# A change to a kernel

A Trainium2 kernel in Tile for eight cores. Each change is traced through the code before it is run; then its result is given, and at the end why.

## The kernel

This version passes the check below.

~~~python
import numpy as np
import ml_dtypes
from concourse import mybir, bass, libnrt
import concourse.tile as tile
dt = mybir.dt
AF = mybir.ActivationFunctionType
ALU = mybir.AluOpType
BF = dt.bfloat16
F32 = dt.float32
AX = mybir.AxisListType
KS = [[0, 1, 2, 18, 19, 0], [3, 4, 5, 15, 16, 17], [6, 7, 8, 12, 13, 14], [8, 9, 10, 10, 11, 12]]
HOME = {}
for _b in range(4):
    for _s in range(6):
        HOME.setdefault(KS[_b][_s], (_b, _s))
WCOLS = list(range(0, 34)) + list(range(94, 128))
NW = 68
NX = 192
def _xc(slot):
    return 32 * slot - (10 if slot > 2 else 0)
def input_shard_spec():
    return {"x": (("core_a", "core_b", "hbm"), None, None, None)}
def _to_rank0(arm):
    rank = arm.logical % 8
    phys = libnrt.logical_to_physical_core_id(arm.logical - rank, arm.node_id_4, trn_type="TRN2")
    mask = libnrt.get_dma_mask_from_physical(arm.pa.phys, phys)
    pa = libnrt.PhysicalAddress.from_phys(phys)
    return rank, phys, mask, pa.rid, pa.pnc
def _reflect(d):
    P = np.zeros((128, 128))
    for a in range(128):
        s = a + d
        s = -s if s < 0 else (254 - s if s > 127 else s)
        P[a, s] = 1
    return P
def _blur(n):
    g = np.exp(-0.5 * np.arange(-4, 5, dtype=np.float64) ** 2)
    g /= g.sum()
    B = np.zeros((n, n))
    for a in range(n):
        for t in range(9):
            B[a, min(max(a + t - 4, 0), n - 1)] += g[t]
    return B
def _consts():
    bf = lambda a: np.ascontiguousarray(a).astype(ml_dtypes.bfloat16)
    f32 = lambda a: np.ascontiguousarray(a).astype(np.float32)
    om = 2 * np.pi / 128
    k = np.arange(20)
    h = np.arange(128)
    al = om * np.outer(k, h + 0.5) + np.pi / 4
    be = om * np.outer(k, h + 0.5)
    A = np.stack([np.stack([np.cos(al) @ _reflect(i - 1), np.sin(al) @ _reflect(i - 1)]) for i in range(3)])
    A = A.transpose(1, 2, 0, 3).reshape(120, 128).T.reshape(64, 2 * 120)
    c1 = np.concatenate([np.concatenate([A, A], 0), np.zeros((128, 16))], 1)
    k2s = np.array(list(range(20)) + [0])
    Bm = np.stack([np.stack([(np.cos(be) @ _reflect(j - 1))[k2s], -(np.sin(be) @ _reflect(j - 1))[k2s]]) for j in range(3)])
    c2 = Bm.transpose(3, 1, 0, 2).reshape(128, 126)
    rep = np.zeros((128, 96))
    rep[0:32] = np.tile(np.eye(32), (1, 3))
    eye3 = np.zeros((128, 32))
    eye3[0:96] = np.tile(np.eye(32), (3, 1))
    blobA = np.concatenate([c2, rep, eye3], 1)
    sc = 2 * np.cos(om * (k[:, None] + k[None]) / 2 + np.pi / 4) * 0.5 / 16384
    cs = np.zeros((4, 32, NX))
    for b in range(4):
        for sl in range(6):
            cs[b, :, _xc(sl) : _xc(sl) + 21] = sc[KS[b][sl]][k2s]
    cs = cs.reshape(128, NX)
    maskg = np.zeros((4, 32, 25))
    for i in range(3):
        for c in range(32):
            maskg[i, c, 3 * (c // 4) + i] = 1
    maskg[1, :, 24] = 1
    blk = np.repeat(np.eye(4), 32, 0)
    blobF = np.concatenate([np.eye(128)[:, 0:72], cs, maskg.reshape(128, 25), blk], 1)
    Bt = _blur(32).T
    Bc = np.zeros((3, 32, 8, 3, 4))
    for g in range(3):
        Bc[g, :, :, g, :] = Bt.reshape(32, 8, 4)
    Bc = Bc.reshape(96, 96)
    Bb = _blur(8).T
    KB = np.zeros((8, 3, 4, 3, 2, 8, 2))
    for g in range(3):
        for a in range(4):
            KB[:, g, a, g, a // 2, :, a % 2] = Bb
    KB = KB.reshape(96, 96)
    mask = (np.abs(np.fft.fftfreq(128)) <= 0.25) * 1.0
    G = _blur(128)
    k21 = np.arange(21)
    a21 = om * np.outer(k21, h)
    cw = (np.cos(a21) @ G.T) * mask
    sw = (np.sin(a21) @ G.T) * mask
    bw = np.zeros((20, 2, 2, NW))
    bw[:, 0, 0] = cw[:20][:, WCOLS]
    bw[:, 0, 1] = -sw[:20][:, WCOLS]
    bw[:, 1, 0] = -sw[1:21][:, WCOLS]
    bw[:, 1, 1] = -cw[1:21][:, WCOLS]
    bw = bw.reshape(20, 4 * NW)
    ch = np.cos(a21) @ G.T
    sh = np.sin(a21) @ G.T
    E = np.zeros((2, 64, 2, 2, 64))
    for i2 in range(2):
        for q, t in enumerate((ch, sh)):
            E[q, 21 * i2 : 21 * i2 + 21, :, i2, :] = t.reshape(21, 64, 2).transpose(0, 2, 1)
    E = E.reshape(128, 256)
    blobB = np.zeros((128, 256 + 192 + 96 + 4 * NW))
    blobB[:, 0:256] = E
    blobB[0:96, 256:352] = Bc
    blobB[0:96, 352:448] = -Bc
    blobB[0:96, 448:544] = KB
    blobB[0:20, 544:] = bw
    return dict(c1=bf(c1), blobA=bf(blobA), blobF=f32(blobF), blobB=bf(blobB))
def kernel(tc, ins, outs):
    nc = tc.nc
    out = outs[0]
    K = {n: nc.inline_tensor(a, name="cst_" + n) for n, a in _consts().items()}
    def load(pool, name, eng, dtype):
        t = pool.tile(list(K[name].shape), dtype, name="t_" + name)
        eng.dma_start(out=t[:], in_=K[name][:, :])
        return t
    def zero(eng, ap):
        eng.memset(ap.bitcast(F32), 0.0)
    with tc.sbuf_pool(name="sb", bufs=1) as sb, tc.psum_pool(name="ps", bufs=1) as ps, tc.manual_schedule():
        def bank(name):
            return ps.tile([128, 512], F32, name=name, tag="bk", bufs=7)
        xt = sb.tile([128, 16, 2, 128], BF, name="xt")
        xsrc = ins["x"][:, :, :, :].flatten().rearrange("(g p f) -> p g f", p=128, f=256)
        XC = ((0, 4), (4, 4), (8, 4), (12, 2), (14, 2))
        def loadx(q, eng):
            p0, np_ = XC[q]
            eng.dma_start(out=xt[:, p0 : p0 + np_].rearrange("p g r w -> p g (r w)"), in_=xsrc[:, p0 : p0 + np_])
        bnp = sb.tile([72, 4], BF, name="bnp")
        def loadbn(n, nm, eng):
            eng.dma_start(out=bnp[:, n : n + 1], in_=ins["L0_conv_bn_" + nm][:].rearrange("(p f) -> p f", f=1))
        loadx(0, nc.sync)
        c1t = load(sb, "c1", nc.scalar, BF)
        loadbn(3, "var", nc.sync)
        loadx(1, nc.scalar)
        loadx(2, nc.sync)
        cwt = sb.tile([72, 32], BF, name="cwt")
        nc.sync.dma_start(out=cwt[:], in_=ins["L0_conv_conv_w"][:, :])
        loadx(3, nc.sync)
        loadx(4, nc.sync)
        blobF = load(sb, "blobF", nc.sync, F32)
        blobA = load(sb, "blobA", nc.sync, BF)
        loadbn(0, "gamma", nc.gpsimd)
        loadbn(2, "mean", nc.gpsimd)
        loadbn(1, "beta", nc.gpsimd)
        lam = sb.tile([32, 3], BF, name="lam")
        nc.gpsimd.dma_start(out=lam[:, 0:1], in_=ins["L0_conv_lamb_l"][:].rearrange("(p f) -> p f", f=1))
        nc.gpsimd.dma_start(out=lam[:, 2:3], in_=ins["L0_conv_inside_all"][:, :, :].rearrange("c a b -> c (a b)"))
        nc.gpsimd.dma_start(out=lam[:, 1:2], in_=ins["L0_conv_lamb_h"][:].rearrange("(p f) -> p f", f=1))
        c1, c2, rep, eye3 = c1t[:], blobA[:, 0:126], blobA[0:32, 126:222], blobA[0:96, 222:254]
        idn, csc, maskg, blkm = blobF[0:72, 0:72], blobF[:, 72:264], blobF[0:96, 264:289], blobF[:, 289:293]
        W = [sb.tile([128, 32, 3, 20], BF, name=f"W{hf}") for hf in range(2)]
        w1 = ins["L1_conv_w1"][:, :, :, :]
        for hf, runs in enumerate((((0, 0, 3), (1, 0, 3), (2, 0, 3), (3, 0, 3)), ((0, 0, 2), (1, 0, 3), (2, 0, 3), (3, 1, 2)))):
            for b, s0, ns in runs:
                k0 = KS[b][3 * hf + s0]
                nc.sync.dma_start(
                    out=W[hf][32 * b : 32 * b + 32, :, s0 : s0 + ns, :].rearrange("p o s k -> p o (s k)"),
                    in_=w1[:, :, k0 : k0 + ns, :].rearrange("i o s k -> i o (s k)"),
                )
        blobB = load(sb, "blobB", nc.sync, BF)
        E, BcT, KB, bw = blobB[:, 0:256], blobB[0:96, 256:448], blobB[0:96, 448:544], blobB[0:20, 544:]
        ones = sb.tile([128, 128], BF, name="ones")
        nc.vector.memset(ones[:], 1.0)
        zz = sb.tile([128, 512], BF, name="zz")
        zero(nc.vector, zz[:])
        dum = sb.tile([1, 1], F32, name="dum")
        nc.vector.memset(dum[:], 0.0)
        VR = [[sb.tile([128, 8, NW], BF, name=f"VR{h}_{r}") for r in range(1, 8)] for h in range(2)]
        def zero_vr(h):
            for r in range(7):
                zero(nc.vector, VR[h][r][:].rearrange("p u w -> p (u w)"))
        zero_vr(0)
        nc.scalar.activation(dum[:], dum[:], AF.Sqrt)
        bnf = sb.tile([72, 2], F32, name="bnf")
        nc.vector.tensor_scalar(bnf[:, 0:1], bnp[:, 3:4], 1e-5, None, ALU.add)
        nc.scalar.activation(bnf[:, 1:2], bnf[:, 0:1], AF.Sqrt)
        sc = sb.tile([72, 2], F32, name="sc")
        nc.vector.reciprocal(sc[:, 0:1], bnf[:, 1:2])
        prod = sb.tile([96, 3, 25], F32, name="prod")
        nc.gpsimd.memset(prod[:], 0.0)
        pooled = sb.tile([33, 96], F32, name="pooled")
        nc.gpsimd.memset(pooled[32:33, :], 1.0)
        T = [sb.tile([20, 16 * 21 + 24], BF, name=f"T{h}") for h in range(2)]
        for h in range(2):
            nc.gpsimd.memset(T[h][:, 0 : 16 * 21 + 1 : 21], 0.0)
            nc.gpsimd.memset(T[h][:, 16 * 21 + 1 :], 0.0)
        NY = 8
        ya = [sb.tile([128, nr, 128], BF, name=f"ya{n}") for n, nr in enumerate((4, 6, 6, 4, 6, 6))]
        ysb = [sb.tile([128, 16, 128], BF, name=f"y{c}") for c in range(NY)]
        def zero_y(y):
            nc.gpsimd.memset(y[:].bitcast(F32)[:, :, 17:47], 0.0)
        for y in ya[0:2]:
            zero_y(y)
        warmup = ps.tile([128, 512], F32, name="warmup", tag="wu", bufs=1)
        def warm(n, w=512):
            for _ in range(n):
                nc.tensor.matmul(warmup[:, 0:w], ones[:], zz[:, 0:w], start=True, stop=True)
        Uf = sb.tile([128, 3840 + 32], BF, name="U")
        zero(nc.vector, Uf[:, 3840:3872])
        U = Uf[:, 0:3840].rearrange("p (c k i m) -> p c k i m", c=2, k=20, i=3)
        warm(5)
        def rows(q, e0, e1):
            p0, np_ = XC[q]
            pu = [bank(f"pu{q}_{i2}") for i2 in range(2)]
            for a in range(np_):
                for r in range(2):
                    for i2 in range(2):
                        sl = slice(64 * i2, 64 * i2 + 64)
                        nc.tensor.matmul(pu[i2][:, 120 * a : 120 * a + 120], xt[sl, p0 + a, r, :], c1[sl, 120 * r : 120 * r + 120], start=r == 0, stop=r == 1)
            for i2, eng in enumerate((e0, e1)):
                m0 = 2 * p0 + i2
                dst = U.rearrange("p c k i m -> p (c k i) m")[:, :, m0 : m0 + 2 * np_ - 1 : 2].rearrange("p f a -> p a f")
                src = pu[i2][:, 0 : 120 * np_].rearrange("p (a f) -> p a f", a=np_)
                if eng is nc.scalar:
                    nc.scalar.copy(dst, src)
                else:
                    eng.tensor_copy(dst, src)
        cw2 = sb.tile([72, 33], F32, name="cw2")
        rows(0, nc.vector, nc.scalar)
        rows(1, nc.vector, nc.scalar)
        nc.gpsimd.tensor_tensor(sc[:, 0:1], sc[:, 0:1], bnp[:, 0:1], ALU.mult)
        nc.gpsimd.tensor_tensor(sc[:, 1:2], sc[:, 0:1], bnp[:, 2:3], ALU.mult)
        nc.gpsimd.tensor_scalar(cw2[:, 0:32], cwt[:], sc[:, 0:1], None, ALU.mult)
        nc.gpsimd.tensor_tensor(cw2[:, 32:33], bnp[:, 1:2], sc[:, 1:2], ALU.subtract)
        rows(2, nc.vector, nc.scalar)
        rows(3, nc.vector, nc.scalar)
        rows(4, nc.scalar, nc.scalar)
        nc.scalar.activation(dum[:], bnf[0:1, 1:2], AF.Tanh)
        cscm = sb.tile([128, NX, 4], F32, name="cscm")
        nc.gpsimd.tensor_tensor(
            cscm[:],
            csc.rearrange("p (x o) -> p x o", o=1).broadcast_to([128, NX, 4]),
            blkm.rearrange("p (o b) -> p o b", o=1).broadcast_to([128, NX, 4]),
            ALU.mult,
        )
        ptb = bank("ptb")
        nc.tensor.transpose(ptb[0:33, 0:72], cw2[:], idn)
        nc.tensor.matmul(ptb[0:96, 72:75], rep, lam[:], start=True, stop=True)
        cwT = sb.tile([33, 72], F32, name="cwT")
        nc.vector.tensor_copy(cwT[:], ptb[0:33, 0:72])
        pv = sb.tile([96, 3], F32, name="pv")
        nc.vector.tensor_copy(pv[:], ptb[0:96, 72:75])
        pm = bank("pm")
        nc.tensor.matmul(pm[0:32, 0:96], U[:, 0, 0, 1, :], ones[:, 0:96], start=True, stop=True)
        c0 = float(np.float32(np.cos(np.pi / 4)).astype(ml_dtypes.bfloat16))
        nc.vector.tensor_scalar(pooled[0:32, :], pm[0:32, 0:96], 1.0 / (16384.0 * c0), None, ALU.mult)
        Zs = sb.tile([96, 20, 3, 21], BF, name="Zs")
        def columns(n):
            Z = bank(f"Z{n}")
            for u in range(5):
                for c in range(2):
                    nc.tensor.matmul(
                        Z[:, 63 * u : 63 * u + 63],
                        Uf[:, 96 * (20 * c + (10 + 5 * n + u) % 20) : 96 * (20 * c + (10 + 5 * n + u) % 20) + 128],
                        c2[:, 63 * c : 63 * c + 63],
                        start=c == 0,
                        stop=c == 1,
                    )
            dst = Zs[:, 5 * n : 5 * n + 5].rearrange("p s j k -> p (s j k)")
            if n == 0:
                nc.vector.tensor_copy(dst, Z[0:96, 0:315])
            else:
                nc.scalar.copy(dst, Z[0:96, 0:315])
        al = sb.tile([96, 3], F32, name="al")
        nc.vector.scalar_tensor_tensor(al[:, 0:1], pv[:, 2:3], 1.0, pv[:, 0:1], ALU.add, ALU.mult)
        ma = sb.tile([96, 24], F32, name="ma")
        nc.vector.tensor_scalar(ma[:], maskg[:, 0:24], al[:, 0:1], None, ALU.mult)
        nc.gpsimd.tensor_scalar(prod[:, 1, 24:25], pv[:, 1:2], 1.0, maskg[:, 24:25], ALU.add, ALU.mult)
        nc.gpsimd.tensor_tensor(al[:, 1:2], pv[:, 2:3], pv[:, 0:1], ALU.mult)
        nc.gpsimd.tensor_scalar(al[:, 2:3], al[:, 1:2], -1.0, maskg[:, 24:25], ALU.mult, ALU.mult)
        Dc = sb.tile([96, 32], BF, name="Dc")
        nc.gpsimd.tensor_scalar(Dc[:], eye3, al[:, 2:3], None, ALU.mult)
        columns(0)
        pf = bank("pf")
        nc.tensor.matmul(pf[0:96, 0:72], pooled[:], cwT[:], start=True, stop=True)
        th = sb.tile([96, 72], F32, name="th")
        nc.scalar.activation(th[:], pf[0:96, 0:72], AF.Tanh)
        columns(1)
        nc.vector.tensor_tensor(
            prod[:, :, 0:24],
            th[:].rearrange("p (x j) -> p j x", j=3),
            ma[:].rearrange("p (o x) -> p o x", o=1).broadcast_to([96, 3, 24]),
            ALU.mult,
        )
        f = sb.tile([96, 3], F32, name="f")
        nc.vector.tensor_reduce(f[:], prod[:], AX.X, ALU.add)
        columns(2)
        D = sb.tile([96, 3, 32], BF, name="D")
        nc.vector.tensor_tensor(
            D[:],
            f[:].rearrange("p (j o) -> p j o", o=1).broadcast_to([96, 3, 32]),
            eye3.rearrange("p (o m) -> p o m", o=1).broadcast_to([96, 3, 32]),
            ALU.mult,
        )
        columns(3)
        warm(2)
        nc.gpsimd.tensor_copy(W[1][0:32, :, 2, :], W[0][0:32, :, 0, :])
        nc.gpsimd.tensor_copy(W[1][96:128, :, 0, :], W[0][96:128, :, 2, :])
        WC = [sb.tile([128, 3, n, 32], BF, name=f"WC{j}") for j, n in enumerate((11, 9))]
        for wc, m0, n in ((WC[0], 0, 11), (WC[1], 11, 9)):
            nc.scalar.copy(wc[:], W[0][:, :, :, m0 : m0 + n].rearrange("p o s k -> p s k o"))
        for y in ya[2:] + ysb[0:6]:
            zero_y(y)
        X = bank("X")
        for runs in (
            ((0, 10, 3), (0, 13, 3), (0, 16, 3), (0, 18, 2)),
            ((3, 8, 3), (3, 5, 3), (3, 2, 3), (2, 0, 1)),
            (None, None, None, (3, 0, 3)),
        ):
            for j in range(3):
                for b, run in enumerate(runs):
                    if run is None:
                        continue
                    s0, z0, ns = run
                    x0 = _xc(s0)
                    o = X[32 * b : 32 * b + 32, x0 : x0 + 32 * ns].rearrange("p (s k) -> p s k", s=ns)[:, :, 0:21]
                    nc.tensor.matmul(o, D[:, j], Zs[:, z0 : z0 + ns, j], start=j == 0, stop=j == 2)
                    if b == 0 and j == 1:
                        nc.tensor.matmul(o[:, 10 - z0, 0:21:20], Dc[:], Zs[:, 10, 1, 0:21:20], start=False, stop=False)
        warm(1)
        S = [sb.tile([128, 6, n, 4], BF, name=f"S{n}") for n in (11, 10)]
        def scale(dst, x0, ns, n):
            xs = X[:, x0 : x0 + 32 * ns].rearrange("p (s k o) -> p s k o", s=ns, o=1)[:, :, 0:n]
            cs = cscm[:, x0 : x0 + 32 * ns, :].rearrange("p (s k) b -> p s k b", s=ns)[:, :, 0:n]
            nc.vector.tensor_tensor(dst, xs.broadcast_to([128, ns, n, 4]), cs, ALU.mult)
        scale(S[0][:], 0, 6, 11)
        scale(S[1][:, 0:3], 11, 3, 10)
        scale(S[1][:, 3:6], 86, 3, 10)
        P = [bank(f"P{hf}") for hf in range(2)]
        Pv = [P[hf][0:96, 0:168].rearrange("p (l s b) -> p l s b", l=21, s=2) for hf in range(2)]
        AB = sb.tile([96, 2, 42, 4], BF, name="AB")
        n = 0
        for part, hf in ((0, 0), (1, 0), (0, 1), (1, 1)):
            w = 11 - part
            for u in range(w):
                m = u + ((11, 0)[hf] if part else (0, 10)[hf])
                for cg in range(3):
                    s = 5 - cg if hf else cg
                    i0 = w * s + u
                    rhs = S[part][:, s, u, :]
                    rhs = bass.AP(rhs.tensor, rhs.offset, [list(rhs.ap[0]), [4 * (6 * w - 1 - 2 * i0), 2], [1, 4]])
                    if hf:
                        wt = W[1][:, :, s - 3, m % 20]
                    elif m % 20 < 11:
                        wt = WC[0][:, s, m % 20, :]
                    else:
                        wt = WC[1][:, s, m - 11, :]
                    nc.tensor.matmul(Pv[hf][32 * cg : 32 * cg + 32, m], wt, rhs, start=True, stop=True)
                n += 1
                if n in (2, 5, 8, 14, 26, 32):
                    nc.tensor.matmul(warmup[96:128, :], ones[:, 0:32], zz[:], start=True, stop=True)
            if part:
                dst = AB[:, :, 21 * hf : 21 * hf + 21].rearrange("p s l b -> p l s b")
                if hf == 0:
                    nc.scalar.copy(dst, Pv[hf])
                else:
                    nc.vector.tensor_copy(dst, Pv[hf])
        zero_vr(1)
        pb = bank("pb")
        pbv = pb[0:96, 0:168].rearrange("p (l b) -> p l b", b=4)
        nc.tensor.matmul(pbv, BcT[:, 0:96], AB[:, 1], start=True, stop=False)
        nc.tensor.matmul(pbv, BcT[:, 0:96], AB[:, 1, ::-1, :], start=False, stop=False)
        nc.tensor.matmul(pbv, BcT[:, 0:96], AB[:, 0], start=False, stop=False)
        nc.tensor.matmul(pbv, BcT[:, 96:192], AB[:, 0, ::-1, :], start=False, stop=True)
        G0 = sb.tile([96, 168], BF, name="G0")
        nc.scalar.copy(G0[:], pb[0:96, 0:168])
        warm(4)
        G1 = sb.tile([96, 168], BF, name="G1")
        with tc.collective(replica_groups=[list(range(8))], shared_outs=[G1[:]], sems=1) as cc:
            (recv,) = cc.sems
            cc.remote_dma_broadcast_einops(G1[:], G0[:], remote_sem=recv, rearrange="R (S a) c -> S (R a) c")
            cc.wait_inc(recv, 16, acquire=[G1[:]])
        for y in ysb[6:]:
            zero_y(y)
        pTs = []
        for hh in range(2):
            pT = bank(f"pT{hh}")
            for kk in range(10):
                b, s = HOME[10 * hh + kk]
                cg, hf = (s, 0) if s < 3 else (5 - s, 1)
                o = 84 * hf + b
                nc.tensor.matmul(pT[0:20, 32 * kk : 32 * kk + 32], G1[:, o : o + 77 : 4], KB[:, 32 * cg : 32 * cg + 32], start=True, stop=True)
            pTs.append(pT)
        warm(2)
        for h in range(2):
            for hh in range(2):
                d = T[h][:, 0:336].rearrange("p (n k) -> p n k", k=21)[:, :, 1 + 10 * hh : 11 + 10 * hh]
                src = pTs[hh][0:20, 0:320].rearrange("p (k n) -> p n k", k=10)[:, 16 * h : 16 * h + 16]
                if hh == 0:
                    nc.vector.tensor_copy(d, src)
                else:
                    nc.scalar.copy(d, src)
        vpieces = ((0, 2, "v"), (2, 3, "s"), (5, 3, "s"), (8, 2, "s"), (10, 3, "s"), (13, 3, "v"))
        V = [sb.tile([128, un, NW], BF, name=f"V{u0}") for u0, un, _ in vpieces]
        def half(n):
            u0, un, eng = vpieces[n]
            pV = bank(f"pV{u0}")
            for u in range(un):
                for sh in range(2):
                    for q in range(2):
                        a = 42 * ((u0 + u) % 8) + 1 - sh
                        nc.tensor.matmul(pV[64 * q : 64 * q + 64, NW * u : NW * u + NW], T[u0 // 8][:, a : a + 64], bw[:, (2 * sh + q) * NW : (2 * sh + q + 1) * NW], start=sh == 0, stop=sh == 1)
            src = pV[:, 0 : NW * un]
            dst = V[n][:].rearrange("p u w -> p (u w)")
            if eng == "v":
                nc.vector.tensor_copy(dst, src)
            else:
                nc.scalar.copy(dst, src)
        oflat = out[:, :, :, :].flatten().rearrange("(b g p f) -> p b g f", b=8, p=128, f=256)
        def image_rows(v, y, row, eng):
            un = v.shape[1]
            py = bank("py")
            pyv = py[:, 0 : 2 * un * NW].rearrange("p (u r w) -> p u r w", u=un, r=2)
            for r in range(2):
                nc.tensor.matmul(pyv[:, :, r], E[:, 128 * r : 128 * r + 128], v, start=True, stop=True)
            yr = y[:, row : row + 2 * un, :]
            yr = bass.AP(yr.tensor, yr.offset, [list(yr.ap[0]), [128, 2 * un], [94, 2], [1, 34]])
            src = pyv.rearrange("p u r (c w) -> p (u r) c w", c=2)
            if eng == "v":
                nc.vector.tensor_copy(yr, src)
            else:
                nc.scalar.copy(yr, src)
        def store(y, lo, hi, g):
            nc.sync.dma_start(out=oflat[:, lo:hi, g, :], in_=y[:].rearrange("p (b r) w -> p b (r w)", r=2))
        for n in range(4):
            half(n)
        image_rows(V[0][:], ya[0], 0, "v")
        store(ya[0], 0, 2, 0)
        image_rows(V[1][:], ya[1], 0, "s")
        store(ya[1], 2, 5, 0)
        image_rows(V[2][:], ya[2], 0, "v")
        store(ya[2], 5, 8, 0)
        half(4)
        half(5)
        image_rows(V[3][:], ya[3], 0, "s")
        store(ya[3], 0, 2, 1)
        image_rows(V[4][:], ya[4], 0, "v")
        store(ya[4], 2, 5, 1)
        image_rows(V[5][:], ya[5], 0, "s")
        store(ya[5], 5, 8, 1)
        with tc.collective(replica_groups=[list(range(8))], shared_outs=[VR[h][r][:] for h in range(2) for r in range(7)], sems=14) as cc:
            for arm in tc.SwitchCoreId([mybir.EngineType.Pool], n=256):
                rank, phys, mask, rid, pnc = _to_rank0(arm)
                if rank == 0:
                    cc.wait_entry_barrier(synchronizes=[])
                    for h in range(2):
                        for r in range(7):
                            cc.wait_inc(cc.sems[7 * h + r], 12 if r < 3 else 6, acquire=[VR[h][r][:]])
                    continue
                eng = [e for e in range(16) if mask >> e & 1]
                for h in range(2):
                    moves = [(V[n], u0 - 8 * h, q) for n, (u0, un, _) in enumerate(vpieces) if u0 // 8 == h for q in range(2)]
                    ne = len(eng) // len(moves)
                    cc.remote_dma_fused([
                        bass.RemoteDMATransfer(
                            dma_engine_mask=sum(1 << e for e in eng[ne * n : ne * n + ne]),
                            srcs=[v[64 * q : 64 * q + 42].rearrange("p u w -> p (u w)")],
                            dsts=[
                                bass.Dst(
                                    VR[h][rank - 1][64 * q : 64 * q + 42, u0 : u0 + v.shape[1]].rearrange("p u w -> p (u w)"),
                                    rid=rid,
                                    pnc=pnc,
                                    write_sem=cc.sems[7 * h + rank - 1].sem,
                                )
                            ],
                            alu_op=bass.HOSTGEN_ALU_COPY,
                        )
                        for n, (v, u0, q) in enumerate(moves)
                    ])
        for arm in tc.SwitchCoreId([mybir.EngineType.PE, mybir.EngineType.DVE, mybir.EngineType.Activation, mybir.EngineType.SP], n=128):
            if arm.logical % 8:
                continue
            n = 0
            pieces = ((0, 3), (3, 3), (6, 2))
            for j in range(14):
                h, r = j // 7, j % 7
                y = ysb[j % NY]
                for u0, un in pieces:
                    image_rows(VR[h][r][:, u0 : u0 + un, :], y, 2 * u0, "vs"[n % 2])
                    n += 1
                store(y, 0, 8, 2 * (r + 1) + h)
~~~

## The check

Each version is built for the chip and then run in the instruction-level simulator with its race detector on. The run must end, and the outputs must be finite and agree with the reference within bounds. A version can fail by a data race, a semaphore race, a deadlock, NaN or inf, wrong values, a read of memory that it has not written, or a refusal by the build. The simulator fills memory that was never written with NaN and refuses most reads of bytes that still belong to an earlier tile. Tile gives a tile its slot at its first write; tiles of one tag take their slots in the order in which the code first writes them, while other ready work may be reordered; a deadlock over slots is found when the kernel is built.

## Change 1, to the kernel above

~~~diff
--- before.py
+++ after.py
@@ -8,7 +8,7 @@
 BF = dt.bfloat16
 F32 = dt.float32
 AX = mybir.AxisListType
-KS = [[0, 1, 2, 18, 19, 0], [3, 4, 5, 15, 16, 17], [6, 7, 8, 12, 13, 14], [8, 9, 10, 10, 11, 12]]
+KS = [[0, 1, 2, 18, 19, 0], [3, 4, 5, 15, 16, 17], [6, 7, 8, 12, 13, 14], [9, 10, 11, 9, 10, 11]]
 HOME = {}
 for _b in range(4):
     for _s in range(6):
@@ -154,13 +154,16 @@
         idn, csc, maskg, blkm = blobF[0:72, 0:72], blobF[:, 72:264], blobF[0:96, 264:289], blobF[:, 289:293]
         W = [sb.tile([128, 32, 3, 20], BF, name=f"W{hf}") for hf in range(2)]
         w1 = ins["L1_conv_w1"][:, :, :, :]
-        for hf, runs in enumerate((((0, 0, 3), (1, 0, 3), (2, 0, 3), (3, 0, 3)), ((0, 0, 2), (1, 0, 3), (2, 0, 3), (3, 1, 2)))):
-            for b, s0, ns in runs:
-                k0 = KS[b][3 * hf + s0]
-                nc.sync.dma_start(
-                    out=W[hf][32 * b : 32 * b + 32, :, s0 : s0 + ns, :].rearrange("p o s k -> p o (s k)"),
-                    in_=w1[:, :, k0 : k0 + ns, :].rearrange("i o s k -> i o (s k)"),
-                )
+        nc.sync.dma_start(
+            out=W[0][:].rearrange("p o s k -> p o (s k)"),
+            in_=bass.AP(w1.tensor, w1.offset, [[60, 4], [12800, 32], [400, 32], [1, 60]]),
+        )
+        for b, ns in ((0, 2), (1, 3), (2, 3)):
+            k0 = KS[b][3]
+            nc.sync.dma_start(
+                out=W[1][32 * b : 32 * b + 32, :, 0:ns, :].rearrange("p o s k -> p o (s k)"),
+                in_=w1[:, :, k0 : k0 + ns, :].rearrange("i o s k -> i o (s k)"),
+            )
         blobB = load(sb, "blobB", nc.sync, BF)
         E, BcT, KB, bw = blobB[:, 0:256], blobB[0:96, 256:448], blobB[0:96, 448:544], blobB[0:20, 544:]
         ones = sb.tile([128, 128], BF, name="ones")
@@ -228,7 +231,7 @@
         nc.gpsimd.tensor_tensor(cw2[:, 32:33], bnp[:, 1:2], sc[:, 1:2], ALU.subtract)
         rows(2, nc.vector, nc.scalar)
         rows(3, nc.vector, nc.scalar)
-        rows(4, nc.scalar, nc.scalar)
+        rows(4, nc.vector, nc.scalar)
         nc.scalar.activation(dum[:], bnf[0:1, 1:2], AF.Tanh)
         cscm = sb.tile([128, NX, 4], F32, name="cscm")
         nc.gpsimd.tensor_tensor(
@@ -249,17 +252,22 @@
         c0 = float(np.float32(np.cos(np.pi / 4)).astype(ml_dtypes.bfloat16))
         nc.vector.tensor_scalar(pooled[0:32, :], pm[0:32, 0:96], 1.0 / (16384.0 * c0), None, ALU.mult)
         Zs = sb.tile([96, 20, 3, 21], BF, name="Zs")
-        def columns(n):
-            Z = bank(f"Z{n}")
+        Zb = {}
+        def columns(n, out=True):
+            Z = Zb[n] = bank(f"Z{n}")
             for u in range(5):
                 for c in range(2):
                     nc.tensor.matmul(
                         Z[:, 63 * u : 63 * u + 63],
-                        Uf[:, 96 * (20 * c + (10 + 5 * n + u) % 20) : 96 * (20 * c + (10 + 5 * n + u) % 20) + 128],
+                        Uf[:, 96 * (20 * c + (9 + 5 * n + u) % 20) : 96 * (20 * c + (9 + 5 * n + u) % 20) + 128],
                         c2[:, 63 * c : 63 * c + 63],
                         start=c == 0,
                         stop=c == 1,
                     )
+            if out:
+                evac(n)
+        def evac(n):
+            Z = Zb[n]
             dst = Zs[:, 5 * n : 5 * n + 5].rearrange("p s j k -> p (s j k)")
             if n == 0:
                 nc.vector.tensor_copy(dst, Z[0:96, 0:315])
@@ -275,11 +283,12 @@
         Dc = sb.tile([96, 32], BF, name="Dc")
         nc.gpsimd.tensor_scalar(Dc[:], eye3, al[:, 2:3], None, ALU.mult)
         columns(0)
+        columns(1, False)
         pf = bank("pf")
         nc.tensor.matmul(pf[0:96, 0:72], pooled[:], cwT[:], start=True, stop=True)
         th = sb.tile([96, 72], F32, name="th")
         nc.scalar.activation(th[:], pf[0:96, 0:72], AF.Tanh)
-        columns(1)
+        evac(1)
         nc.vector.tensor_tensor(
             prod[:, :, 0:24],
             th[:].rearrange("p (x j) -> p j x", j=3),
@@ -299,28 +308,19 @@
         columns(3)
         warm(2)
         nc.gpsimd.tensor_copy(W[1][0:32, :, 2, :], W[0][0:32, :, 0, :])
-        nc.gpsimd.tensor_copy(W[1][96:128, :, 0, :], W[0][96:128, :, 2, :])
-        WC = [sb.tile([128, 3, n, 32], BF, name=f"WC{j}") for j, n in enumerate((11, 9))]
-        for wc, m0, n in ((WC[0], 0, 11), (WC[1], 11, 9)):
-            nc.scalar.copy(wc[:], W[0][:, :, :, m0 : m0 + n].rearrange("p o s k -> p s k o"))
+        nc.gpsimd.tensor_copy(W[1][96:128, :, 0, :], W[0][96:128, :, 0, :])
+        WC = [sb.tile([128, 3, n, 32], BF, name=f"WC{j}") for j, n in enumerate((11, 10))]
+        nc.scalar.copy(WC[0][:], W[0][:, :, :, 0:11].rearrange("p o s k -> p s k o"))
         for y in ya[2:] + ysb[0:6]:
             zero_y(y)
         X = bank("X")
-        for runs in (
-            ((0, 10, 3), (0, 13, 3), (0, 16, 3), (0, 18, 2)),
-            ((3, 8, 3), (3, 5, 3), (3, 2, 3), (2, 0, 1)),
-            (None, None, None, (3, 0, 3)),
-        ):
+        for s0, zs in ((0, (11, 14, 17, 0)), (3, (9, 6, 3, 0))):
             for j in range(3):
-                for b, run in enumerate(runs):
-                    if run is None:
-                        continue
-                    s0, z0, ns = run
-                    x0 = _xc(s0)
-                    o = X[32 * b : 32 * b + 32, x0 : x0 + 32 * ns].rearrange("p (s k) -> p s k", s=ns)[:, :, 0:21]
-                    nc.tensor.matmul(o, D[:, j], Zs[:, z0 : z0 + ns, j], start=j == 0, stop=j == 2)
+                for b, z0 in enumerate(zs):
+                    o = X[32 * b : 32 * b + 32, _xc(s0) : _xc(s0) + 96].rearrange("p (s k) -> p s k", s=3)[:, :, 0:21]
+                    nc.tensor.matmul(o, D[:, j], Zs[:, z0 : z0 + 3, j], start=j == 0, stop=j == 2)
                     if b == 0 and j == 1:
-                        nc.tensor.matmul(o[:, 10 - z0, 0:21:20], Dc[:], Zs[:, 10, 1, 0:21:20], start=False, stop=False)
+                        nc.tensor.matmul(o[:, 11 - z0, 0:21:20], Dc[:], Zs[:, 11, 1, 0:21:20], start=False, stop=False)
         warm(1)
         S = [sb.tile([128, 6, n, 4], BF, name=f"S{n}") for n in (11, 10)]
         def scale(dst, x0, ns, n):
@@ -330,35 +330,36 @@
         scale(S[0][:], 0, 6, 11)
         scale(S[1][:, 0:3], 11, 3, 10)
         scale(S[1][:, 3:6], 86, 3, 10)
-        P = [bank(f"P{hf}") for hf in range(2)]
-        Pv = [P[hf][0:96, 0:168].rearrange("p (l s b) -> p l s b", l=21, s=2) for hf in range(2)]
+        nc.vector.tensor_copy(W[1][96:128, :, 1:3, :], W[0][96:128, :, 1:3, :])
+        nc.scalar.copy(WC[1][:], W[1][:, :, :, 0:10].rearrange("p o s k -> p s k o"))
         AB = sb.tile([96, 2, 42, 4], BF, name="AB")
         n = 0
         for part, hf in ((0, 0), (1, 0), (0, 1), (1, 1)):
             w = 11 - part
+            m0 = (11, 0)[hf] if part else (0, 10)[hf]
+            Pv = bank(f"P{part}{hf}")[0:96, 0 : 8 * w].rearrange("p (l s b) -> p l s b", l=w, s=2)
             for u in range(w):
-                m = u + ((11, 0)[hf] if part else (0, 10)[hf])
+                m = m0 + u
                 for cg in range(3):
                     s = 5 - cg if hf else cg
                     i0 = w * s + u
                     rhs = S[part][:, s, u, :]
                     rhs = bass.AP(rhs.tensor, rhs.offset, [list(rhs.ap[0]), [4 * (6 * w - 1 - 2 * i0), 2], [1, 4]])
-                    if hf:
-                        wt = W[1][:, :, s - 3, m % 20]
-                    elif m % 20 < 11:
-                        wt = WC[0][:, s, m % 20, :]
+                    if hf == part:
+                        wt = WC[hf][:, s - 3 * hf, m, :]
                     else:
-                        wt = WC[1][:, s, m - 11, :]
-                    nc.tensor.matmul(Pv[hf][32 * cg : 32 * cg + 32, m], wt, rhs, start=True, stop=True)
+                        wt = W[hf][:, :, s - 3 * hf, m % 20]
+                    nc.tensor.matmul(Pv[32 * cg : 32 * cg + 32, u], wt, rhs, start=True, stop=True)
                 n += 1
                 if n in (2, 5, 8, 14, 26, 32):
                     nc.tensor.matmul(warmup[96:128, :], ones[:, 0:32], zz[:], start=True, stop=True)
-            if part:
-                dst = AB[:, :, 21 * hf : 21 * hf + 21].rearrange("p s l b -> p l s b")
-                if hf == 0:
-                    nc.scalar.copy(dst, Pv[hf])
-                else:
-                    nc.vector.tensor_copy(dst, Pv[hf])
+            dst = AB[:, :, 21 * hf + m0 : 21 * hf + m0 + w].rearrange("p s l b -> p l s b")
+            if hf:
+                nc.vector.tensor_copy(dst, Pv)
+            elif part:
+                nc.scalar.copy(dst, Pv)
+            else:
+                nc.vector.tensor_copy(dst, Pv)
         zero_vr(1)
         pb = bank("pb")
         pbv = pb[0:96, 0:168].rearrange("p (l b) -> p l b", b=4)
@@ -385,7 +386,8 @@
                 o = 84 * hf + b
                 nc.tensor.matmul(pT[0:20, 32 * kk : 32 * kk + 32], G1[:, o : o + 77 : 4], KB[:, 32 * cg : 32 * cg + 32], start=True, stop=True)
             pTs.append(pT)
-        warm(2)
+        warm(1)
+        warm(1, 256)
         for h in range(2):
             for hh in range(2):
                 d = T[h][:, 0:336].rearrange("p (n k) -> p n k", k=21)[:, :, 1 + 10 * hh : 11 + 10 * hh]
@@ -426,14 +428,16 @@
                 nc.scalar.copy(yr, src)
         def store(y, lo, hi, g):
             nc.sync.dma_start(out=oflat[:, lo:hi, g, :], in_=y[:].rearrange("p (b r) w -> p b (r w)", r=2))
-        for n in range(4):
+        for n in range(3):
             half(n)
+        warm(1, 256)
         image_rows(V[0][:], ya[0], 0, "v")
         store(ya[0], 0, 2, 0)
         image_rows(V[1][:], ya[1], 0, "s")
         store(ya[1], 2, 5, 0)
         image_rows(V[2][:], ya[2], 0, "v")
         store(ya[2], 5, 8, 0)
+        half(3)
         half(4)
         half(5)
         image_rows(V[3][:], ya[3], 0, "s")
~~~

### Trace

1. The hunks in order:
   - `KS[3]` becomes 9,10,11,9,10,11. This feeds `HOME` and `cs`.
   - W[0] arrives in one DMA with a hand-built source. W[1] arrives in three DMAs, with none for partitions 96-127.
   - `rows(4)` evacuates pu4_0 on VectorE.
   - `columns` splits off `evac`, and the column base goes from 10 to 9.
   - Z1 is written before pf and evacuated after th.
   - The fill of W[1][96:128] is split over GpSimd and VectorE. WC[1] now copies W[1], 10 columns.
   - The X loop becomes two groups of three slots for all four b.
   - P becomes four banks, with four AB copies.
   - Warm-up counts change, and `half(3)` moves after three `image_rows`.

2. Is the W[0] source address right? w1 is indexed i, o, s, k with k and s both 20 long, so its strides are 12800, 400, 20, 1. The source is `[[60, 4], [12800, 32], [400, 32], [1, 60]]`. Block b starts at 60b, which is s=3b, and KS[b][0] is 0,3,6,9, so each block gets its three planes. The last element is 180+31*12800+31*400+59=409439, and the tensor has 409600, so it stays inside. Destination partition order p=32b+i equals the walk of the first two source dims. Both sides hold 4*32*32*60=245760 elements.

3. The source has shape [4,32,32,60] and the destination [128,32,60]. The SBUF side takes partitions from its dim 0 only, as the Trainium skill's DMA page demands, and only the DRAM side is blocked, which that page recommends. Runs are 120 bytes: 4096 in all, over 4 engines by the slowest dims 4 and 128, so 1024 each, far below 65,535. Whether the builder insists on equal shapes is not in the printed lines. This stays a residual risk.

4. Who fills W[1]?
   - b=0: s 0:2 by DMA from k0=18, and s=2 from `W[0][0:32, :, 0, :]`, which is plane 0. Wanted: 18,19,0.
   - b=1: DMA 15..17. b=2: DMA 12..14.
   - b=3 wants 9,10,11. GpSimd writes s=0 from W[0] s=0 (9), and `nc.vector.tensor_copy(W[1][96:128, :, 1:3, :], ...)` writes 10 and 11.
   
   All 128 partitions of all three slots are written before `nc.scalar.copy(WC[1][:], W[1]...)` in code order, and Tile supplies the waits between engines. Both operands of the copies start at one partition.

5. Zs contents: slot i holds column (9+i)%20. So slot 0 is 9, slot 3 is 12, slot 6 is 15, slot 9 is 18, slot 11 is 0, slot 14 is 3, slot 17 is 6. The X starts (11,14,17,0) give 0-2, 3-5, 6-8, 9-11. The starts (9,6,3,0) give 18,19,0; 15-17; 12-14; 9-11. Both rows equal KS. The last source index is 17+3=20, the end of Zs. The Uf slice still peaks at 96*39+128=3872, the tile's width.

6. The Dc correction belongs to column 0. `o[:, 11 - z0, 0:21:20]` gives row 0 for z0=11 and row 2 for z0=9, both column 0, and reads Zs[:, 11, 1], also column 0. It issues after j=0 wrote with `start` and before j=2.

7. Do X groups clear each other's bits? Quadrant b finishes j=0..2 of slots 0-2 before slots 3-5 begin, since the s0 loop is outermost. `first_mm` clears the bits of its own bank × quadrants, not data, so starting s0=3 loses no open sum. Columns: s0=0 writes 0-20, 32-52, 64-84; s0=3 writes 86-106, 118-138, 150-170. They are disjoint.

8. Reads of X by `scale`: S[0] reads 32s..32s+10, up to 170; slot 3 at 96 is k=10 of base 86. S[1] reads 11-20, 43-52, 75-84 and 86-95, 118-127, 150-159. Every column was written in all four partition blocks.

9. Mirror symmetry: the second rhs block sits at slot 5-s, u'=w-1-u. This needs KS[b][s]+KS[b][5-s]=20 (mod 20). For b=3: 9+11, 10+10, 11+9. It holds. `BcT` with `AB[..., ::-1, :]` pairs l with 41-l, so m with 20-m, unchanged. HOME now gives 9→(3,0), 10→(3,1), 11→(3,2), 12→(2,3); all 20 keys exist.

10. Weights in the P loop:
    - (0,0): m=0..10, WC[0] index 0..10 of 11.
    - (1,0): m0=11, m=11..20, W[0] with m%20, last 0.
    - (0,1): m0=10, m=10..20, W[1], s-3 in 2,1,0.
    - (1,1): m=0..9, `WC[hf][:, s - 3 * hf, m, :]` index 0..9 of 10.
    
    The AB ranges are 0:11, 11:21, 31:42, 21:31, which tile 0:42. Each P view is 8w=88 or 80 columns, all written for 96 partitions before its copy.

11. Bank conflicts: the P00 copy on VectorE runs beside PE writes to P10, in another bank. Pad matmuls go to `warmup`, a separate bank. pu4_0 and pu4_1 are two banks for VectorE and ScalarE.

12. Slots of tag bk, 7 bufs: pu 0-9, ptb 10, pm 11, Z0 12, Z1 13, pf 14, Z2 15, Z3 16, X 17, P00..P11 18-21, pb 22, pT 23-24. Z1 needs tile 6 (pu3_0), already copied. P00 needs pm; P10 and P01 need Z0 and pf; th, which reads pf, comes before Z1's evac on ScalarE, and PE issues pf after Z1 without waiting for that evac. P11 needs Z1. No tile waits for a reader that is later than its own writer, so no cycle.

13. VectorE order: scales, W[1] copy, P00 copy. ScalarE: WC[0], WC[1], P10 copy. PE's (0,0) uses WC[0] and S[0] only, and (0,1) waits for W[1]. None of those producers waits on a P tile, so it drains.

14. `half(3)`: V[3] uses T[1], complete since both T loops ran. It is still before `image_rows(V[3][:], ...)` and before the send. The open pV and py tiles number at most six ahead of `half(3)`, each with its copy already in order on its engine.

15. Space grows 3*1*32*2=192 B per partition. Small.

16. Forecast: indices, symmetry and coverage all close. The riskiest new access is the W[0] load; its addresses close by the stride list against `KS`, leaving only the unseen shape handling of the builder, which would be a refusal. A pass is expected.

Verdict before the run: it passes the check (chance of passing: 84 in 100).

### Result

The version passed the check.

## Why change 1 passed

A near version read memory that it had not written, or went out of bounds:

~~~text
concourse.bass_interp.WorkerFailure: Worker process crashed during simulation: 1 (exit code 1), 2 (exit code 1), 3 (exit code 1), 4 (exit code 1), 5 (exit code 1), 6 (exit code 1), 7 (exit code 1), 8 (exit code 1)
Worker 1 raised RuntimeError: Attempt to read data for sbuf tensor W1_126 (id: 14) accessed memory that's partially uninitialized
(The other workers' errors are in this exception's `raised`, and on stderr.)
~~~

From that version to this one:

~~~diff
--- before.py
+++ after.py
@@ -312,5 +312,4 @@
         WC = [sb.tile([128, 3, n, 32], BF, name=f"WC{j}") for j, n in enumerate((11, 10))]
         nc.scalar.copy(WC[0][:], W[0][:, :, :, 0:11].rearrange("p o s k -> p s k o"))
-        nc.scalar.copy(WC[1][:], W[1][:, :, :, 0:10].rearrange("p o s k -> p s k o"))
         for y in ya[2:] + ysb[0:6]:
             zero_y(y)
@@ -333,4 +332,5 @@
         scale(S[1][:, 3:6], 86, 3, 10)
         nc.vector.tensor_copy(W[1][96:128, :, 1:3, :], W[0][96:128, :, 1:3, :])
+        nc.scalar.copy(WC[1][:], W[1][:, :, :, 0:10].rearrange("p o s k -> p s k o"))
         AB = sb.tile([96, 2, 42, 4], BF, name="AB")
         n = 0
~~~

The easiest place to break is the fill of `W[1]`. No DMA writes its partitions 96 to 127 any longer. `nc.gpsimd.tensor_copy(W[1][96:128, :, 0, :], W[0][96:128, :, 0, :])` fills slot 0, and `nc.vector.tensor_copy(W[1][96:128, :, 1:3, :], W[0][96:128, :, 1:3, :])` fills slots 1 and 2. `nc.scalar.copy(WC[1][:], W[1][:, :, :, 0:10]...)` reads all three slots on all 128 partitions. Here it stands after the VectorE copy. Tile takes dependencies from the order in which the code issues accesses, so the ScalarE read waits for that write.

In the near version the same ScalarE line stood directly after the `WC[0]` copy, ahead of the VectorE write. The code order then gave it no dependency on that write. Its message, "sbuf tensor W1_126 ... accessed memory that's partially uninitialized", fits this: two slots of the last 32 partitions had no writer yet, while the rest did. The two versions differ in that line's place alone, so the later place is what cures the read. The rule comes from the code and the message. The contents agree too: `W[0]` holds planes 9, 10, 11 there, as the new `KS[3]` asks. Behaviour on a chip: not run.

The trace in hindsight. The forecast was right. Step 4 decided it: it listed the writer of every slot of `W[1]`, found the GpSimd and VectorE copies covering partitions 96 to 127, and placed both before the `WC[1]` copy in code order, exactly what the near version lacked. Recounted: the last source element 409439, the `Uf` end 3872, the tag order with P00 as tile 18 reusing tile 11, and the 192 added bytes all hold. Step 2 rested on the shape of `w1`, which is not printed and was inferred from the stride list. Step 3 left open whether the builder accepts a `[4, 32, 32, 60]` source against a `[128, 32, 60]` destination; the build and the run settle that it does.

To carry over. When a change replaces a DMA fill of part of a tile by on-chip copies on several engines, list the writer of every slot and partition range, and check that each stands in the code before the first instruction that reads the whole range.
